# A change to a kernel

A Trainium2 kernel in Tile. Each change is traced through the code before it is run; then its result is given, and at the end why.

## The inputs

From the reference program:

~~~python
kernel_name = 'mk_adaln_ffn_d1_seqx_r4_e95f4a'
_drawn_inputs = setup_inputs
def setup_inputs(seed: int=0):
    np.random.seed(seed)
    _w = jnp.asarray
    def _rec_inputs():
        import jax
        import jax.numpy as jnp
        _rk = jax.random.key(seed)
        x = -7.109e-05 + 0.9999 * jax.random.normal(jax.random.fold_in(_rk, 1), (64, 64, 1024), jnp.float32)
        _lenS = 64 - jax.random.randint(jax.random.fold_in(_rk, 7), (64,), 0, max(1, 64 // 4) + 1, jnp.int32)
        _lenS2 = 64 - jax.random.randint(jax.random.fold_in(_rk, 8), (64,), 0, max(1, 64 // 4) + 1, jnp.int32)
        itok_B_0_15 = jax.random.randint(jax.random.fold_in(_rk, 11), (64,), 0, 16, jnp.int32)
        return (x, itok_B_0_15)
    x, itok_B_0_15 = _rec_inputs()
    def _L0_cond_setup():
        import jax, jax.numpy as jnp
        import numpy as np
        B, C, T = (64, 64, 1024)
        S, D = (16, 64)
        key = jax.random.key(seed)
        k1, k2, k3 = jax.random.split(key, 3)
        x = jax.random.normal(k1, (B, C, T), dtype=jnp.float32)
        condition = jax.random.randint(k2, (B,), 0, S, dtype=jnp.int64)
        bound = float(np.sqrt(6.0 / C))
        weights = jax.random.uniform(k3, (S, C, D), dtype=jnp.float32, minval=-bound, maxval=bound)
        return {'x': x, 'condition': condition, 'weights': weights}
    _L0_cond_all = _L0_cond_setup()
    _L0_cond_in = {k: v for k, v in _L0_cond_all.items() if k in ('weights',)}
    del _L0_cond_all
    def _L0_ffn_setup():
        import jax, jax.numpy as jnp
        import numpy as np
        BATCH, SEQ, D = (2, 512, 1024)
        K, TOPK, RANK = (64, 16, 16)
        ALPHA = 32.0
        SCALING = ALPHA / RANK
        key = jax.random.key(seed)
        k1, k2, k3, k4 = jax.random.split(key, 4)
        x = jax.random.normal(k1, (BATCH, SEQ, D), dtype=jnp.float32)
        A = jax.random.normal(k2, (K, RANK, D), dtype=jnp.float32) * 0.02
        B = jax.random.normal(k3, (K, D, RANK), dtype=jnp.float32) * 0.02
        Wr = jax.random.normal(k4, (K, D), dtype=jnp.float32) * 0.02
        return {'x': x, 'A': A, 'B': B, 'Wr': Wr}
    _L0_ffn_all = _L0_ffn_setup()
    _L0_ffn_in = {k: v for k, v in _L0_ffn_all.items() if k in ('A', 'B', 'Wr')}
    del _L0_ffn_all
    return {'x': x, 'itok_B_0_15': itok_B_0_15, 'L0_cond_weights': _L0_cond_in['weights'], 'L0_ffn_A': _L0_ffn_in['A'], 'L0_ffn_B': _L0_ffn_in['B'], 'L0_ffn_Wr': _L0_ffn_in['Wr']}
def setup_inputs(seed=0):
    import zlib
    import numpy as np
    out = dict(_drawn_inputs(seed))
    spreads = {}
    factors = {}
    for name, (base, spread) in spreads.items():
        noise = np.random.default_rng([zlib.crc32(name.encode()), seed]).standard_normal(out[name].shape)
        drawn = base * np.exp(spread * noise) if base else spread * noise
        out[name] = jnp.asarray(drawn.astype(out[name].dtype))
    for name, factor in factors.items():
        out[name] = (out[name] * factor).astype(out[name].dtype)
    return out
~~~

## The kernel

This version passes the check below.

~~~python
from contextlib import ExitStack
import concourse.bass as bass
import concourse.tile as tile
from concourse import mybir
from concourse.bass import ds, ts
from concourse.masks import make_identity
from concourse._compat import with_exitstack
F32 = mybir.dt.float32
I32 = mybir.dt.int32
AF = mybir.ActivationFunctionType
ALU = mybir.AluOpType
PSUM = bass.MemoryType.PSUM
P = 128
BANK = 512
TOPK = 16
SCALING = 2.0
TAKEN = -3.0e38
@with_exitstack
def kernel_body(
    ctx: ExitStack,
    tc: tile.TileContext,
    x: bass.AP,
    cond: bass.AP,
    cw: bass.AP,
    a_t: bass.AP,
    b_t: bass.AP,
    wr_t: bass.AP,
    out: bass.AP,
):
    nc = tc.nc
    N, T = x.shape
    B = cond.shape[1]
    C, D = N // B, cw.shape[1]
    KR = a_t.shape[1]
    K = wr_t.shape[1]
    R = KR // K
    NT = N // P
    TC = T // P
    RC = KR // P
    NH = KR // BANK
    NO = T // BANK
    KH = K // NH
    assert 2 * C == P and C == D and TC * D == BANK and TOPK == 16
    const = ctx.enter_context(tc.tile_pool(name="const", bufs=1))
    xp = ctx.enter_context(tc.tile_pool(name="xp", bufs=5))
    work = ctx.enter_context(tc.tile_pool(name="work", bufs=2))
    small = ctx.enter_context(tc.tile_pool(name="small", bufs=3))
    ps_y = ctx.enter_context(tc.tile_pool(name="ps_y", bufs=2, space=PSUM))
    ps_s = ctx.enter_context(tc.tile_pool(name="ps_s", bufs=1, space=PSUM))
    ps = ctx.enter_context(tc.tile_pool(name="ps", bufs=5, space=PSUM))
    cond_b = const.tile([P, B], I32)
    nc.sync.dma_start(cond_b, cond.to_broadcast([P, B]))
    row_i = const.tile([P, 1], I32)
    nc.gpsimd.iota(row_i, [[0, 1]], base=0, channel_multiplier=1)
    row = const.tile([P, 1], F32)
    nc.vector.tensor_copy(row[:C], row_i[:C])
    nc.vector.tensor_scalar(row[C:], row_i[C:], float(C), None, ALU.subtract)
    idx = const.tile([P, NT], I32)
    for j in range(2):
        h = slice(j * C, (j + 1) * C)
        nc.vector.tensor_scalar(
            idx[h],
            cond_b[h].rearrange("p (n j) -> p n j", j=2)[:, :, j],
            float(C),
            row[h],
            ALU.mult,
            ALU.add,
        )
    w_all = const.tile([P, NT, D], F32)
    def gather(i: int):
        nc.gpsimd.indirect_dma_start(
            out=w_all[:, i, :],
            out_offset=None,
            in_=cw,
            in_offset=bass.IndirectOffsetOnAxis(ap=idx[:, i : i + 1], axis=0),
        )
    xs = {}
    def load_x(i: int):
        xs[i] = xp.tile([P, T], F32, tag="x", name=f"x_{i}")
        nc.sync.dma_start(xs[i], x[ts(i, P), :])
    gather(0)
    load_x(0)
    ident = const.tile([P, P], F32)
    make_identity(nc, ident)
    wr_sb = const.tile([P, TC, K], F32)
    nc.scalar.dma_start(wr_sb, wr_t.rearrange("(c p) k -> p c k", p=P))
    load_x(1)
    a_sb, b_sb = [], []
    for c in range(TC):
        t = const.tile([P, KR], F32, name=f"a_{c}")
        (nc.sync if c % 2 else nc.scalar).dma_start(t, a_t[ts(c, P), :])
        a_sb.append(t)
    for c in range(RC):
        t = const.tile([P, T], F32, name=f"b_{c}")
        (nc.sync if c % 2 else nc.scalar).dma_start(t, b_t[ts(c, P), :])
        b_sb.append(t)
    load_x(2)
    for i in range(1, NT):
        gather(i)
    def condition(i: int):
        y_t = work.tile([P, TC, P], F32, tag="y_t", name=f"y_t_{i}")
        halves = [
            ps_y.tile([P, TC, D], F32, tag="y", name=f"y_{i}_{j}") for j in range(2)
        ]
        for c in range(TC):
            for j in range(2):
                h = slice(j * C, (j + 1) * C)
                nc.tensor.matmul(
                    halves[j][:, c, :],
                    lhsT=xs[i][h, ts(c, P)],
                    rhs=w_all[h, i, :],
                    start=True,
                    stop=True,
                )
        nc.vector.tensor_copy(y_t[:, :, 0:D], halves[0])
        nc.scalar.copy(y_t[:, :, D : 2 * D], halves[1])
        sc_ps = ps_s.tile([P, K], F32, tag="s", name=f"s_{i}")
        for c in range(TC):
            nc.tensor.matmul(
                sc_ps,
                lhsT=y_t[:, c, :],
                rhs=wr_sb[:, c, :],
                start=(c == 0),
                stop=(c == TC - 1),
            )
        return y_t, sc_ps
    def route(i: int, sc_ps):
        sc = small.tile([P, K], F32, tag="sc", name=f"sc_{i}")
        nc.vector.tensor_copy(sc, sc_ps)
        top = small.tile([P, 16], F32, tag="top", name=f"top_{i}")
        left = small.tile([P, K], F32, tag="left", name=f"left_{i}")
        left2 = small.tile([P, K], F32, tag="left2", name=f"left2_{i}")
        nc.vector.max(top[:, 0:8], sc)
        neg = small.tile([P, 1], F32, tag="neg", name=f"neg_{i}")
        nc.vector.tensor_scalar(neg, top[:, 0:1], -1.0, None, ALU.mult)
        e = small.tile([P, K], F32, tag="e", name=f"e_{i}")
        nc.scalar.activation(e, sc, AF.Exp, bias=neg, scale=1.0)
        nc.vector.match_replace(
            out=left, in_to_replace=top[:, 0:8], in_values=sc, imm_value=TAKEN
        )
        nc.vector.max(top[:, 8:16], left)
        nc.vector.match_replace(
            out=left2, in_to_replace=top[:, 8:16], in_values=left, imm_value=TAKEN
        )
        g = small.tile([P, K], F32, tag="g", name=f"g_{i}")
        total = small.tile([P, 1], F32, tag="total", name=f"total_{i}")
        nc.vector.scalar_tensor_tensor(
            g, left2, TAKEN, e, ALU.is_le, ALU.mult, accum_out=total
        )
        inv = small.tile([P, 1], F32, tag="inv", name=f"inv_{i}")
        nc.vector.reciprocal(inv, total)
        nc.vector.tensor_scalar(g, g, inv, None, ALU.mult)
        return g
    def experts_in(i: int, y_t, g):
        hs = [ps.tile([P, BANK], F32, tag="ps", name=f"h_{i}_{j}") for j in range(NH)]
        for c in range(TC):
            for j in range(NH):
                nc.tensor.matmul(
                    hs[j],
                    lhsT=y_t[:, c, :],
                    rhs=a_sb[c][:, ts(j, BANK)],
                    start=(c == 0),
                    stop=(c == TC - 1),
                )
        hg = work.tile([P, KR], F32, tag="hg", name=f"hg_{i}")
        for j in range(NH):
            nc.vector.tensor_tensor(
                hg[:, ts(j, BANK)].rearrange("p (k r) -> p k r", r=R),
                hs[j].rearrange("p (k r) -> p k r", r=R),
                g[:, ts(j, KH)].unsqueeze(2).to_broadcast([P, KH, R]),
                ALU.mult,
            )
        return hg
    def experts_out(i: int, hg):
        hg_t = work.tile([P, RC, P], F32, tag="hg_t", name=f"hg_t_{i}")
        per = BANK // P
        for q in range(RC // per):
            tp = ps.tile([P, per, P], F32, tag="ps", name=f"tp_{i}_{q}")
            for c in range(per):
                nc.tensor.transpose(tp[:, c, :], hg[:, ts(q * per + c, P)], ident)
            nc.scalar.copy(hg_t[:, ts(q, per), :], tp)
        os = [ps.tile([P, BANK], F32, tag="ps", name=f"o_{i}_{j}") for j in range(NO)]
        for c in range(RC):
            for j in range(NO):
                nc.tensor.matmul(
                    os[j],
                    lhsT=hg_t[:, c, :],
                    rhs=b_sb[c][:, ts(j, BANK)],
                    start=(c == 0),
                    stop=(c == RC - 1),
                )
        o_sb = work.tile([P, T], F32, tag="o_sb", name=f"o_sb_{i}")
        for j in range(NO):
            nc.vector.scalar_tensor_tensor(
                o_sb[:, ts(j, BANK)],
                os[j],
                SCALING,
                xs[i][:, ts(j, BANK)],
                ALU.mult,
                ALU.add,
            )
        nc.sync.dma_start(out[ts(i, P), :], o_sb)
    y_t, sc_ps = condition(0)
    g = route(0, sc_ps)
    for i in range(NT):
        if i + 3 < NT:
            load_x(i + 3)
        hg = experts_in(i, y_t, g)
        if i + 1 < NT:
            y_t, sc_ps = condition(i + 1)
            g = route(i + 1, sc_ps)
        experts_out(i, hg)
        xs.pop(i)
_OUT = (64, 64, 1024)
def kernel(x, itok_B_0_15, L0_cond_weights, L0_ffn_A, L0_ffn_B, L0_ffn_Wr):
    import numpy as np
    import concourse.bacc as bacc
    from concourse.bass_utils import run_bass_kernel_spmd
    B, C, T = x.shape
    K, R, _ = L0_ffn_A.shape
    laid = {
        "x": np.asarray(x).reshape(B * C, T),
        "cond": np.asarray(itok_B_0_15).reshape(1, B),
        "cw": np.asarray(L0_cond_weights).reshape(-1, L0_cond_weights.shape[2]),
        "a_t": np.asarray(L0_ffn_A).reshape(K * R, T).T,
        "b_t": np.asarray(L0_ffn_B).transpose(0, 2, 1).reshape(K * R, T),
        "wr_t": np.asarray(L0_ffn_Wr).T,
    }
    nc = bacc.Bacc("TRN2", target_bir_lowering=False, num_devices=1)
    arrays, args = {}, []
    for name, a in laid.items():
        a = np.ascontiguousarray(a)
        arrays[f"in_{name}_dram"] = a
        args.append(
            nc.dram_tensor(
                f"in_{name}_dram", a.shape, mybir.dt.from_np(a.dtype), kind="ExternalInput"
            ).ap()
        )
    out = nc.dram_tensor("out_dram", (B * C, T), F32, kind="ExternalOutput").ap()
    with tile.TileContext(nc) as tc:
        kernel_body(tc, *args, out)
    r = run_bass_kernel_spmd(nc, [arrays], core_ids=[0])
    return r.results[0]["out_dram"].reshape(_OUT)
~~~

## The check

Each version is built for the chip and then run in the instruction-level simulator with its race detector on. The run must end, and the outputs must be finite and agree with the reference within bounds. A version can fail by a data race, a semaphore race, a deadlock, NaN or inf, wrong values, a read of memory that it has not written, or a refusal by the build. The simulator fills memory that was never written with NaN and refuses most reads of bytes that still belong to an earlier tile. Tile gives a tile its slot at its first write; tiles of one tag take their slots in the order in which the code first writes them, while other ready work may be reordered; a deadlock over slots is found when the kernel is built.

## Change 1, to the kernel above

~~~diff
--- before.py
+++ after.py
@@ -15,11 +15,17 @@
 TOPK = 16
 SCALING = 2.0
 TAKEN = -3.0e38
+TPG = 4
+CH = 4
+HN = TPG * P // 2
+HALF = BANK // 2
+RING = 14
 @with_exitstack
 def kernel_body(
     ctx: ExitStack,
     tc: tile.TileContext,
     x: bass.AP,
+    x_t: bass.AP,
     cond: bass.AP,
     cw: bass.AP,
     a_t: bass.AP,
@@ -33,23 +39,62 @@
     C, D = N // B, cw.shape[1]
     KR = a_t.shape[1]
     K = wr_t.shape[1]
-    R = KR // K
     NT = N // P
-    TC = T // P
-    RC = KR // P
-    NH = KR // BANK
-    NO = T // BANK
-    KH = K // NH
-    assert 2 * C == P and C == D and TC * D == BANK and TOPK == 16
+    NG = NT // TPG
+    HT = T // 2
+    assert 2 * C == P and C == D and KR == T and HT == BANK == CH * P and TOPK == 16
+    assert 2 * K == P and NT % TPG == 0
     const = ctx.enter_context(tc.tile_pool(name="const", bufs=1))
-    xp = ctx.enter_context(tc.tile_pool(name="xp", bufs=5))
-    work = ctx.enter_context(tc.tile_pool(name="work", bufs=2))
-    small = ctx.enter_context(tc.tile_pool(name="small", bufs=3))
-    ps_y = ctx.enter_context(tc.tile_pool(name="ps_y", bufs=2, space=PSUM))
+    blocks = ctx.enter_context(tc.tile_pool(name="blocks", bufs=1))
+    extra = ctx.enter_context(tc.tile_pool(name="extra", bufs=3))
+    xp = ctx.enter_context(tc.tile_pool(name="xp", bufs=1))
+    small = ctx.enter_context(tc.tile_pool(name="small", bufs=2))
+    mp = ctx.enter_context(tc.tile_pool(name="mp", bufs=5))
+    rp = ctx.enter_context(tc.tile_pool(name="rp", bufs=4))
+    acc = ctx.enter_context(tc.tile_pool(name="acc", bufs=7, space=PSUM))
     ps_s = ctx.enter_context(tc.tile_pool(name="ps_s", bufs=1, space=PSUM))
-    ps = ctx.enter_context(tc.tile_pool(name="ps", bufs=5, space=PSUM))
+    ctx.enter_context(tc.manual_schedule())
+    apool = ctx.enter_context(tc.tile_pool(name="apool", bufs=1, side="right"))
+    first_group = ctx.enter_context(ExitStack())
+    bpool = first_group.enter_context(tc.tile_pool(name="bpool", bufs=1, side="right"))
+    bsum = first_group.enter_context(tc.tile_pool(name="bsum", bufs=3, side="right"))
+    def add(o, a, b):
+        nc.vector.tensor_tensor(o, a, b, ALU.add)
+    def sub(o, a, b):
+        nc.vector.tensor_tensor(o, a, b, ALU.subtract)
+    xq = {}
+    def load_x(g: int, i: int, j: int, parts: int = 1, then=()):
+        t = xq[g, i, j] = xp.tile([P, CH, HN], F32, tag=f"x{i}{j}", name=f"x_{g}_{i}{j}")
+        for k in range(parts):
+            s = ts(k, CH // parts)
+            nc.sync.dma_start(t[:, s, :], x_t[g, i, j][:, s, :])
+            for f in then[k : k + 1]:
+                f()
+    def block_of(src, r, c):
+        return src[ts(r, HT), ts(c, BANK)].rearrange("(c p) k -> p c k", p=P)
+    def load_block(name, src, r, c, pool):
+        t = pool.tile([P, CH, BANK], F32, name=name)
+        nc.sync.dma_start(t, block_of(src, r, c))
+        return t
     cond_b = const.tile([P, B], I32)
-    nc.sync.dma_start(cond_b, cond.to_broadcast([P, B]))
+    nc.scalar.dma_start(cond_b, cond.to_broadcast([P, B]))
+    a11 = apool.tile([P, CH, BANK], F32, name="a11")
+    def load_a11(k):
+        s = ts(k, CH // 2)
+        return lambda: nc.sync.dma_start(a11[:, s, :], block_of(a_t, 0, 0)[:, s, :])
+    load_x(0, 0, 0, 2, (load_a11(0), load_a11(1)))
+    load_x(0, 1, 0)
+    a21 = load_block("a21", a_t, 1, 0, apool)
+    load_x(0, 0, 1)
+    load_x(0, 1, 1)
+    a12 = load_block("a12", a_t, 0, 1, apool)
+    wr_sb = const.tile([P, 2 * CH, K], F32)
+    nc.sync.dma_start(wr_sb, wr_t.rearrange("(c p) k -> p c k", p=P))
+    a22 = load_block("a22", a_t, 1, 1, apool)
+    b12 = load_block("b12", b_t, 0, 1, bpool)
+    b22 = load_block("b22", b_t, 1, 1, bpool)
+    b11 = load_block("b11", b_t, 0, 0, bpool)
+    b21 = load_block("b21", b_t, 1, 0, bpool)
     row_i = const.tile([P, 1], I32)
     nc.gpsimd.iota(row_i, [[0, 1]], base=0, channel_multiplier=1)
     row = const.tile([P, 1], F32)
@@ -66,151 +111,574 @@
             ALU.mult,
             ALU.add,
         )
-    w_all = const.tile([P, NT, D], F32)
-    def gather(i: int):
-        nc.gpsimd.indirect_dma_start(
-            out=w_all[:, i, :],
-            out_offset=None,
-            in_=cw,
-            in_offset=bass.IndirectOffsetOnAxis(ap=idx[:, i : i + 1], axis=0),
-        )
-    xs = {}
-    def load_x(i: int):
-        xs[i] = xp.tile([P, T], F32, tag="x", name=f"x_{i}")
-        nc.sync.dma_start(xs[i], x[ts(i, P), :])
-    gather(0)
-    load_x(0)
     ident = const.tile([P, P], F32)
     make_identity(nc, ident)
-    wr_sb = const.tile([P, TC, K], F32)
-    nc.scalar.dma_start(wr_sb, wr_t.rearrange("(c p) k -> p c k", p=P))
-    load_x(1)
-    a_sb, b_sb = [], []
-    for c in range(TC):
-        t = const.tile([P, KR], F32, name=f"a_{c}")
-        (nc.sync if c % 2 else nc.scalar).dma_start(t, a_t[ts(c, P), :])
-        a_sb.append(t)
-    for c in range(RC):
-        t = const.tile([P, T], F32, name=f"b_{c}")
-        (nc.sync if c % 2 else nc.scalar).dma_start(t, b_t[ts(c, P), :])
-        b_sb.append(t)
-    load_x(2)
-    for i in range(1, NT):
-        gather(i)
-    def condition(i: int):
-        y_t = work.tile([P, TC, P], F32, tag="y_t", name=f"y_t_{i}")
-        halves = [
-            ps_y.tile([P, TC, D], F32, tag="y", name=f"y_{i}_{j}") for j in range(2)
+    two_i = const.tile([P, K], F32)
+    nc.vector.tensor_tensor(two_i, ident[:, 0:K], ident[:, K:P], ALU.add)
+    ws = {}
+    def gather(g: int):
+        w_st = small.tile([P, TPG, D], F32, tag="w_st", name=f"w_st_{g}")
+        for i in range(TPG):
+            n = g * TPG + i
+            nc.gpsimd.indirect_dma_start(
+                out=w_st[:, i, :],
+                out_offset=None,
+                in_=cw,
+                in_offset=bass.IndirectOffsetOnAxis(ap=idx[:, n : n + 1], axis=0),
+            )
+        ws[g] = w_st
+    gather(0)
+    hb = {
+        (i, j): blocks.tile([P, CH, HN], F32, name=f"hb{i}{j}") for i in range(2) for j in range(2)
+    }
+    gg = blocks.tile([P, TPG * P], F32, name="gg")
+    def scores_t(st):
+        g = st["g"]
+        s = ps_s.tile([P, 2, HN], F32, tag="s", name=f"st_{g}")
+        for h in range(2):
+            for c in range(2 * CH):
+                e = slice((c % 2) * K, (c % 2 + 1) * K)
+                nc.tensor.matmul(
+                    s[e, h, :],
+                    lhsT=wr_sb[:, c, :],
+                    rhs=xq[g, c // CH, h][:, c % CH, :],
+                    start=(h == 0 and c < 2),
+                    stop=(c >= 2 * CH - 2),
+                    skip_group_check=True,
+                )
+        st_sb = small.tile([P, 2 * HN], F32, tag="st_sb", name=f"st_sb_{g}", bufs=1)
+        nc.scalar.copy(st_sb, s.rearrange("p h n -> p (h n)"))
+        st["st"] = st_sb
+    def turn(st):
+        g = st["g"]
+        sp = ps_s.tile([P, TPG, K], F32, tag="s", name=f"sp_{g}")
+        for i in range(TPG):
+            nc.tensor.matmul(
+                sp[:, i, :], lhsT=st["st"][:, ts(i, P)], rhs=two_i, start=True, stop=True
+            )
+        zr = small.tile([P, TPG, K], F32, tag="zr", name=f"zr_{g}", bufs=1)
+        nc.scalar.copy(zr, sp)
+        st["zr"] = zr
+    def scores(st):
+        g = st["g"]
+        sw = ps_s.tile([P, TPG, K], F32, tag="s", name=f"sw_{g}")
+        for i in range(TPG):
+            for j in range(2):
+                r = slice(j * C, (j + 1) * C)
+                nc.tensor.matmul(
+                    sw[r, i, :], lhsT=ws[g][r, i, :], rhs=st["zr"][r, i, :], start=True, stop=True
+                )
+        scs = small.tile([P, TPG, K], F32, tag="sc", name=f"sc_{g}", bufs=1)
+        nc.scalar.copy(scs, sw)
+        st["sc"] = scs
+    def route_top(st):
+        g, scs = st["g"], st["sc"]
+        top = small.tile([P, TPG, 16], F32, tag="tops", name=f"tops_{g}", bufs=1)
+        neg = small.tile([P, TPG], F32, tag="negs", name=f"negs_{g}", bufs=1)
+        e = small.tile([P, TPG, K], F32, tag="es", name=f"es_{g}", bufs=1)
+        total = small.tile([P, TPG], F32, tag="totals", name=f"totals_{g}", bufs=1)
+        inv = small.tile([P, TPG], F32, tag="invs", name=f"invs_{g}", bufs=1)
+        for i in range(TPG):
+            nc.vector.max(top[:, i, 0:8], scs[:, i, :])
+        nc.vector.tensor_scalar(neg, top[:, :, 0], -1.0, None, ALU.mult)
+        st.update(top=top, neg=neg, e=e, total=total, inv=inv)
+    def exps(st, *tiles):
+        for i in tiles:
+            nc.scalar.activation(
+                st["e"][:, i, :],
+                st["sc"][:, i, :],
+                AF.Exp,
+                bias=st["neg"][:, i : i + 1],
+                scale=1.0,
+            )
+    def rest(st, *tiles):
+        g, top, e, total, inv = (st[k] for k in ("g", "top", "e", "total", "inv"))
+        for i in tiles:
+            left = small.tile([P, K], F32, tag="left", name=f"left_{g}_{i}", bufs=1)
+            left2 = small.tile([P, K], F32, tag="left2", name=f"left2_{g}_{i}", bufs=1)
+            nc.vector.match_replace(
+                out=left,
+                in_to_replace=top[:, i, 0:8],
+                in_values=st["sc"][:, i, :],
+                imm_value=TAKEN,
+            )
+            nc.vector.max(top[:, i, 8:16], left)
+            nc.vector.match_replace(
+                out=left2, in_to_replace=top[:, i, 8:16], in_values=left, imm_value=TAKEN
+            )
+            nc.vector.scalar_tensor_tensor(
+                e[:, i, :],
+                left2,
+                TAKEN,
+                e[:, i, :],
+                ALU.is_le,
+                ALU.mult,
+                accum_out=total[:, i : i + 1],
+            )
+            if i + 1 == TPG:
+                nc.vector.reciprocal(inv, total)
+                nc.vector.tensor_scalar(inv, inv, SCALING, None, ALU.mult)
+    def scaled(st):
+        st["g2"] = []
+        for i in range(TPG):
+            g2 = small.tile([P, 2, K], F32, tag=f"g2_{i}", name=f"g2_{st['g']}_{i}", bufs=1)
+            nc.scalar.activation(
+                g2,
+                st["e"][:, i, :].unsqueeze(1).to_broadcast([P, 2, K]),
+                AF.Copy,
+                scale=st["inv"][:, i : i + 1],
+            )
+            st["g2"].append(g2)
+    def gates(st):
+        gp = ps_s.tile([P, TPG, P], F32, tag="s", name=f"gp_{st['g']}")
+        for i in range(TPG):
+            nc.tensor.transpose(gp[:, i, :], st["g2"][i].rearrange("p a k -> p (a k)"), ident)
+        nc.scalar.copy(gg.rearrange("p (i n) -> p i n", n=P), gp)
+    def gated(st, i, j):
+        g, z = st["g"], st["z"].pop((i, j))
+        zp = [acc.tile([P, CH, 2, D], F32, tag="acc", name=f"zp_{g}_{i}{j}_{b}") for b in range(2)]
+        for c in range(CH):
+            for s in range(2):
+                for b in range(2):
+                    r = slice(b * C, (b + 1) * C)
+                    for e in range(2):
+                        nc.tensor.matmul(
+                            zp[b][e * D : (e + 1) * D, c, s, :],
+                            lhsT=z[r, s, ds(c * P + e * D, D)],
+                            rhs=ws[g][r, 2 * i + s, :],
+                            start=True,
+                            stop=True,
+                        )
+        def tokens(t):
+            return t.rearrange("p c (s b d) -> p c s b d", s=2, b=2)
+        g_ij = tokens(gg[:, ts(i, HN)].unsqueeze(1).to_broadcast([P, CH, HN]))
+        for b in range(2):
+            nc.vector.tensor_tensor(
+                tokens(hb[j, i])[:, :, :, b, :], zp[b], g_ij[:, :, :, b, :], ALU.mult
+            )
+    def left_sums(l):
+        l11, l12, l21, l22 = l[0, 0], l[1, 0], l[0, 1], l[1, 1]
+        ops = {"p1": l11, "p2": l12, "p4": l22}
+        def tile_of(p):
+            ops[p] = extra.tile([P, CH, HN], F32, tag="ex", name=f"sum_{p}")
+            return ops[p]
+        def s3():
+            sub(l21, l11, l21)
+            ops["p7"] = l21
+        def s2():
+            sub(tile_of("p6"), l22, ops["p7"])
+        def s1():
+            add(tile_of("p5"), ops["p6"], l11)
+        def s4():
+            sub(tile_of("p3"), l12, ops["p6"])
+        def s1_s2():
+            add(tile_of("p5"), l21, l22)
+            sub(tile_of("p6"), ops["p5"], l11)
+        return ops, {"s1": s1, "s2": s2, "s3": s3, "s4": s4, "s1_s2": s1_s2}
+    LEAVES = ("p1", "p2", "p3", "p6", "p4", "p7", "p5")
+    STAY = ("p1", "p2", "p3", "p5")
+    RAW = ("p1", "p2", "p3")
+    PARENTS = ("p1", "p2", "p4", "p6", "p7", "p5", "p3")
+    def quads(t, w):
+        return [[t[:, 2 * i : 2 * i + 2, ts(j, w)] for j in range(2)] for i in range(2)]
+    leaf_d = {}
+    for k in "ho":
+        for j in PARENTS:
+            for p in LEAVES:
+                if k == "o" or p not in STAY:
+                    leaf_d[k, j, p] = tc.dram_tile([P, 2, HALF], F32, name=f"{k}_{j}_{p}")
+    for j, (r, c) in {"p1": (0, 0), "p2": (1, 0), "p3": (1, 1)}.items():
+        (q11, _), (q21, q22) = quads(block_of(b_t, r, c), HALF)
+        leaf_d.update({("o", j, "p1"): q11, ("o", j, "p2"): q21, ("o", j, "p3"): q22})
+    def leaf_steps(k, j, block, pool):
+        (q11, q12), (q21, q22) = quads(block, HALF)
+        made = {}
+        def raw():
+            for t, p in ((q11, "p1"), (q21, "p2"), (q22, "p3")):
+                nc.sync.dma_start(leaf_d[k, j, p], t)
+        def step(op_, p, a, b):
+            def f():
+                made[p] = pool.tile([P, 2, HALF], F32, tag="leaf", name=f"{k}s_{j}_{p}")
+                op_(made[p], *(made[v] if isinstance(v, str) else v for v in (a, b)))
+                nc.sync.dma_start(leaf_d[k, j, p], made[p])
+            return f
+        if k == "o":
+            steps = [
+                step(sub, "p5", q12, q11),
+                step(sub, "p6", q22, "p5"),
+                step(sub, "p4", q21, "p6"),
+                step(sub, "p7", q22, q12),
+            ]
+            return steps if j in RAW else [raw] + steps
+        stay.update({(k, j, "p1"): q11, (k, j, "p2"): q21, (k, j, "p3"): q22, (k, j, "p5"): q12})
+        return [
+            step(sub, "p7", q22, q12),
+            lambda: sub(q12, q12, q11),
+            step(sub, "p6", q22, q12),
+            step(sub, "p4", q21, "p6"),
         ]
-        for c in range(TC):
-            for j in range(2):
-                h = slice(j * C, (j + 1) * C)
+    parents, to_fetch, ring, stay = [], [], [], {}
+    def order_of_use():
+        for n in range(len(parents) + 1):
+            for p in LEAVES:
+                m = n - 1 if p in ("p3", "p4") else n
+                if 0 <= m < len(parents):
+                    par = parents[m]
+                    if par["level"] == 2 and (par["kind"] == "o" or p not in STAY):
+                        to_fetch.append((par["kind"], par["j"], p))
+    def fetch():
+        if to_fetch:
+            key = to_fetch.pop(0)
+            t = pools["bp"].tile([P, 2, HALF], F32, tag="b", name="l{}_{}_{}".format(*key))
+            nc.sync.dma_start(t, leaf_d[key])
+            ring.append((key, t))
+    def weights(k, j, p):
+        if (k, j, p) in stay:
+            return stay[k, j, p]
+        key, t = ring.pop(0)
+        assert key == (k, j, p)
+        return t
+    pools = {}
+    def parent(kind, st, j, level, left, whole, done):
+        g = st["g"]
+        par = {"kind": kind, "g": g, "j": j, "level": level, "done": done}
+        def begin():
+            m = mp.tile([P, 2, BANK], F32, tag="m", name=f"m_{g}_{kind}_{j}")
+            q = [[m[:, i, ts(k, HALF)] for k in range(2)] for i in range(2)]
+            par.update(m=m, q=q, bank={}, val={})
+        def half(s):
+            b = par["bank"][s] = acc.tile(
+                [P, BANK], F32, tag="acc", name=f"{kind}_{g}_{j}_{s}"
+            )
+            for c in range(CH):
+                piece(s, c)
+            nc.scalar.copy(par["m"][:, s, :], b)
+        def piece(s, c):
+            nc.tensor.matmul(
+                par["bank"][s],
+                lhsT=left()[j][:, c, ts(s, P)],
+                rhs=whole[j][:, c, :],
+                start=c == 0,
+                stop=c == CH - 1,
+                skip_group_check=True,
+            )
+        def both():
+            for s in range(2):
+                par["bank"][s] = acc.tile([P, BANK], F32, tag="acc", name=f"{kind}_{g}_{j}_{s}")
+            for c in range(CH):
+                for s in range(2):
+                    piece(s, c)
+            for s in range(2):
+                nc.scalar.copy(par["m"][:, s, :], par["bank"][s])
+        def prepare():
+            lp = pools["lp"]
+            t1, t2, t3, t4 = (
+                lp.tile([P, 2, P], F32, tag=n, name=f"l_{n}") for n in ("t1", "t2", "t3", "t4")
+            )
+            (l11, l21), (l12, l22) = quads(left()[j], P)
+            add(t1, l21, l22)
+            sub(t2, t1, l11)
+            sub(t3, l11, l21)
+            sub(t4, l12, t2)
+            par["leaf"] = dict(p1=l11, p2=l12, p3=t4, p4=l22, p5=t1, p6=t2, p7=t3)
+        def mm(bank, p, first):
+            w, v = weights(kind, j, p), par["leaf"][p]
+            for c in range(2):
                 nc.tensor.matmul(
-                    halves[j][:, c, :],
-                    lhsT=xs[i][h, ts(c, P)],
-                    rhs=w_all[h, i, :],
-                    start=True,
-                    stop=True,
+                    bank,
+                    lhsT=v[:, c, :],
+                    rhs=w[:, c, :],
+                    start=first and c == 0,
+                    stop=c == 1,
+                    skip_group_check=True,
                 )
-        nc.vector.tensor_copy(y_t[:, :, 0:D], halves[0])
-        nc.scalar.copy(y_t[:, :, D : 2 * D], halves[1])
-        sc_ps = ps_s.tile([P, K], F32, tag="s", name=f"s_{i}")
-        for c in range(TC):
-            nc.tensor.matmul(
-                sc_ps,
-                lhsT=y_t[:, c, :],
-                rhs=wr_sb[:, c, :],
-                start=(c == 0),
-                stop=(c == TC - 1),
-            )
-        return y_t, sc_ps
-    def route(i: int, sc_ps):
-        sc = small.tile([P, K], F32, tag="sc", name=f"sc_{i}")
-        nc.vector.tensor_copy(sc, sc_ps)
-        top = small.tile([P, 16], F32, tag="top", name=f"top_{i}")
-        left = small.tile([P, K], F32, tag="left", name=f"left_{i}")
-        left2 = small.tile([P, K], F32, tag="left2", name=f"left2_{i}")
-        nc.vector.max(top[:, 0:8], sc)
-        neg = small.tile([P, 1], F32, tag="neg", name=f"neg_{i}")
-        nc.vector.tensor_scalar(neg, top[:, 0:1], -1.0, None, ALU.mult)
-        e = small.tile([P, K], F32, tag="e", name=f"e_{i}")
-        nc.scalar.activation(e, sc, AF.Exp, bias=neg, scale=1.0)
-        nc.vector.match_replace(
-            out=left, in_to_replace=top[:, 0:8], in_values=sc, imm_value=TAKEN
-        )
-        nc.vector.max(top[:, 8:16], left)
-        nc.vector.match_replace(
-            out=left2, in_to_replace=top[:, 8:16], in_values=left, imm_value=TAKEN
-        )
-        g = small.tile([P, K], F32, tag="g", name=f"g_{i}")
-        total = small.tile([P, 1], F32, tag="total", name=f"total_{i}")
-        nc.vector.scalar_tensor_tensor(
-            g, left2, TAKEN, e, ALU.is_le, ALU.mult, accum_out=total
-        )
-        inv = small.tile([P, 1], F32, tag="inv", name=f"inv_{i}")
-        nc.vector.reciprocal(inv, total)
-        nc.vector.tensor_scalar(g, g, inv, None, ALU.mult)
-        return g
-    def experts_in(i: int, y_t, g):
-        hs = [ps.tile([P, BANK], F32, tag="ps", name=f"h_{i}_{j}") for j in range(NH)]
-        for c in range(TC):
-            for j in range(NH):
-                nc.tensor.matmul(
-                    hs[j],
-                    lhsT=y_t[:, c, :],
-                    rhs=a_sb[c][:, ts(j, BANK)],
-                    start=(c == 0),
-                    stop=(c == TC - 1),
+            if (kind, j, p) not in stay:
+                fetch()
+        par.update(begin=begin, half=half, both=both, prepare=prepare, mm=mm)
+        return par
+    def run(par, before, after, hooks):
+        two = par and par["level"] == 2
+        tail = before and before["level"] == 2
+        def bank(n):
+            par["bank"][n] = acc.tile(
+                [P, HALF], F32, tag="acc", name=f"{par['kind']}_{par['g']}_{par['j']}_{n}"
+            )
+            return par["bank"][n]
+        def copied(n):
+            par["val"][n] = pools["lt"].tile([P, HALF], F32, tag=n, name=f"l_{n}")
+            nc.scalar.copy(par["val"][n], par["bank"]["x"])
+        def part(pr, i, j, n, v):
+            add(pr["q"][i][j], pr["bank"][n], pr["val"][v])
+        def third():
+            before["mm"](before["bank"]["x"], "p3", False)
+            nc.scalar.copy(before["q"][0][1], before["bank"]["x"])
+        def fourth():
+            before["mm"](before["bank"]["w"], "p4", False)
+            part(before, 1, 0, "w", "a")
+        if par:
+            par["begin"]()
+        if two:
+            par["mm"](bank("x"), "p1", True)
+            copied("r1")
+            par["mm"](bank("y"), "p2", True)
+            part(par, 0, 0, "y", "r1")
+        elif par and hooks["both"]:
+            par["both"]()
+        elif par:
+            par["half"](0)
+        if tail:
+            third()
+        if two:
+            par["mm"](par["bank"]["x"], "p6", False)
+            copied("a")
+        if tail:
+            fourth()
+        for f in hooks["mid"]:
+            f()
+        if after and after["level"] == 2:
+            after["prepare"]()
+        if two:
+            par["mm"](bank("w"), "p7", True)
+            par["mm"](par["bank"]["x"], "p5", False)
+            copied("b")
+            part(par, 1, 1, "w", "b")
+        elif par and not hooks["both"]:
+            par["half"](1)
+        if before:
+            before["done"](before["m"])
+        for f in hooks["end"]:
+            f()
+    def z_parents(st, order, levels, whole):
+        st["z"] = {}
+        held, m_ = set(), {}
+        def done(j):
+            def f(m):
+                m_[j] = m
+                held.add(j)
+                if j == "p2":
+                    add(m, m, m_["p1"])
+                    st["z"][0, 0] = m
+                elif j == "p6":
+                    add(m_["p1"], m_["p1"], m)
+                elif j == "p3":
+                    add(m_["p1"], m_["p1"], m)
+                    st["z"][0, 1] = m_["p1"]
+                if j == "p7":
+                    assert "p6" in held
+                    add(m, m, m_["p1"])
+                if {"p7", "p4"} <= held and (1, 0) not in held:
+                    held.add((1, 0))
+                    add(m_["p4"], m_["p4"], m_["p7"])
+                    st["z"][1, 0] = m_["p4"]
+                if {"p7", "p4", "p5"} <= held and (1, 1) not in held:
+                    held.add((1, 1))
+                    add(m_["p7"], m_["p7"], m_["p5"])
+                    st["z"][1, 1] = m_["p7"]
+                    add(m_["p1"], m_["p1"], m_["p5"])
+            return f
+        return [
+            parent("h", st, j, n, lambda: st["x_ops"], whole, done(j))
+            for j, n in zip(order, levels)
+        ]
+    def load_res(st):
+        g = st["g"]
+        st["os"] = {}
+        for i, j in ((0, 0), (1, 0), (1, 1), (0, 1)):
+            o = st["os"][i, j] = rp.tile([P, 2, BANK], F32, tag="o", name=f"o_{g}_{i}{j}")
+            nc.sync.dma_start(
+                o,
+                x[ds((g * TPG + 2 * i) * P, 2 * P), ts(j, BANK)].rearrange("(s p) t -> p s t", p=P),
+            )
+    def o_parents(st, order, levels, whole):
+        g = st["g"]
+        m_ = {}
+        def into(i, j, t, last=False):
+            o = st["os"][i, j]
+            add(o, o, t)
+            if last:
+                nc.sync.dma_start(
+                    out[ds((g * TPG + 2 * i) * P, 2 * P), ts(j, BANK)].rearrange(
+                        "(s p) t -> p s t", p=P
+                    ),
+                    o,
                 )
-        hg = work.tile([P, KR], F32, tag="hg", name=f"hg_{i}")
-        for j in range(NH):
-            nc.vector.tensor_tensor(
-                hg[:, ts(j, BANK)].rearrange("p (k r) -> p k r", r=R),
-                hs[j].rearrange("p (k r) -> p k r", r=R),
-                g[:, ts(j, KH)].unsqueeze(2).to_broadcast([P, KH, R]),
-                ALU.mult,
-            )
-        return hg
-    def experts_out(i: int, hg):
-        hg_t = work.tile([P, RC, P], F32, tag="hg_t", name=f"hg_t_{i}")
-        per = BANK // P
-        for q in range(RC // per):
-            tp = ps.tile([P, per, P], F32, tag="ps", name=f"tp_{i}_{q}")
-            for c in range(per):
-                nc.tensor.transpose(tp[:, c, :], hg[:, ts(q * per + c, P)], ident)
-            nc.scalar.copy(hg_t[:, ts(q, per), :], tp)
-        os = [ps.tile([P, BANK], F32, tag="ps", name=f"o_{i}_{j}") for j in range(NO)]
-        for c in range(RC):
-            for j in range(NO):
-                nc.tensor.matmul(
-                    os[j],
-                    lhsT=hg_t[:, c, :],
-                    rhs=b_sb[c][:, ts(j, BANK)],
-                    start=(c == 0),
-                    stop=(c == RC - 1),
-                )
-        o_sb = work.tile([P, T], F32, tag="o_sb", name=f"o_sb_{i}")
-        for j in range(NO):
-            nc.vector.scalar_tensor_tensor(
-                o_sb[:, ts(j, BANK)],
-                os[j],
-                SCALING,
-                xs[i][:, ts(j, BANK)],
-                ALU.mult,
-                ALU.add,
-            )
-        nc.sync.dma_start(out[ts(i, P), :], o_sb)
-    y_t, sc_ps = condition(0)
-    g = route(0, sc_ps)
-    for i in range(NT):
-        if i + 3 < NT:
-            load_x(i + 3)
-        hg = experts_in(i, y_t, g)
-        if i + 1 < NT:
-            y_t, sc_ps = condition(i + 1)
-            g = route(i + 1, sc_ps)
-        experts_out(i, hg)
-        xs.pop(i)
+        def done(j):
+            def f(m):
+                m_[j] = m
+                if j == "p1":
+                    into(0, 0, m)
+                elif j == "p2":
+                    into(0, 0, m, True)
+                elif j == "p6":
+                    add(m_["p1"], m_["p1"], m)
+                    into(1, 0, m_["p1"], {"p7", "p4"} <= m_.keys())
+                elif j == "p4":
+                    into(1, 0, m, {"p7", "p6"} <= m_.keys())
+                elif j == "p7":
+                    into(1, 1, m)
+                    into(1, 0, m, {"p4", "p6"} <= m_.keys())
+                elif j == "p5":
+                    assert {"p6", "p7"} <= m_.keys()
+                    add(m, m, m_["p1"])
+                    into(1, 1, m, True)
+                    into(0, 1, m)
+                else:
+                    assert "p5" in m_
+                    into(0, 1, m, True)
+            return f
+        return [
+            parent("o", st, j, n, lambda: st["h_ops"], whole, done(j))
+            for j, n in zip(order, levels)
+        ]
+    at2 = apool.tile([P, CH, BANK], F32, name="at2")
+    at3 = apool.tile([P, CH, BANK], F32, name="at3")
+    at4 = apool.tile([P, CH, BANK], F32, name="at4")
+    ar = {"p1": a11, "p2": a21, "p3": a22, "p4": at4, "p5": a12, "p6": at2, "p7": at3}
+    bt2 = bpool.tile([P, CH, BANK], F32, name="bt2")
+    bt3 = bpool.tile([P, CH, BANK], F32, name="bt3")
+    br = {"p1": b11, "p2": b21, "p3": b22, "p4": b21, "p5": b12, "p6": bt2, "p7": bt3}
+    sts = [{"g": g} for g in range(NG)]
+    H0 = ("p1", "p2", "p5", "p6", "p7", "p4", "p3")
+    O0 = ("p1", "p2", "p7", "p6", "p4", "p5", "p3")
+    for st in sts:
+        first = st["g"] == 0
+        st["h"] = len(parents)
+        lv = {0: (1,) * 7, 1: (1, 1, 1, 1, 2, 2, 2)}.get(st["g"], (2,) * 7)
+        parents += z_parents(st, H0 if first else PARENTS, lv, ar)
+        st["o"] = len(parents)
+        lv = (1,) * 7 if first else (2,) * 7
+        parents += o_parents(st, O0 if first else PARENTS, lv, br)
+    order_of_use()
+    hooks = [{"mid": [], "end": [], "both": False} for _ in parents]
+    hooks.append({"mid": [], "end": [], "both": False})
+    hooks[0]["both"] = True
+    def at(n, when, f, *args):
+        hooks[n][when].append(lambda: f(*args))
+    def x_operands(st):
+        l = {(i, j): xq[st["g"], i, j] for i in range(2) for j in range(2)}
+        st["x_ops"], st["x_sums"] = left_sums(l)
+    def h_operands(st):
+        st["h_ops"], st["h_sums"] = left_sums(hb)
+    def sums(st, which, *steps):
+        for s in steps:
+            st[which][s]()
+    def a_sums(which):
+        t1, t2, t3, t4 = a12, at2, at3, at4
+        if which == 1:
+            sub(t1, a12, a11)
+        elif which == 2:
+            sub(t2, a22, t1)
+        elif which == 3:
+            sub(t3, t2, a11)
+        else:
+            sub(t4, a21, t2)
+    def b_sums(which):
+        if which == 1:
+            sub(b12, b12, b11)
+        elif which == 2:
+            sub(bt2, b22, b12)
+        elif which == 3:
+            sub(bt3, bt2, b11)
+        else:
+            sub(b21, b21, bt2)
+    def steps_of(lst, n):
+        for _ in range(n):
+            if lst:
+                lst.pop(0)()
+    b_steps = [
+        f for j in ("p2", "p1", "p3", "p5", "p6", "p7", "p4") for f in leaf_steps("o", j, br[j], bsum)
+    ]
+    def a_leaf(j):
+        for f in leaf_steps("h", j, ar[j], pools["al"]):
+            f()
+    def second_level():
+        first_group.close()
+        for n, b in (("bp", RING), ("lp", 2), ("lt", 2), ("al", 3)):
+            pools[n] = ctx.enter_context(tc.tile_pool(name=n, bufs=b, reuse_waits="tile"))
+    def first_fetches():
+        for _ in range(RING):
+            fetch()
+    st, nxt = sts[0], sts[1]
+    h, o = st["h"], st["o"]
+    x_operands(st)
+    a_sums(1)
+    sums(st, "x_sums", "s1_s2")
+    a_sums(2)
+    at(h + 1, "mid", a_sums, 3)
+    at(h + 1, "end", scores_t, st)
+    at(h + 1, "end", sums, st, "x_sums", "s3")
+    at(h + 2, "mid", turn, st)
+    at(h + 2, "mid", a_sums, 4)
+    at(h + 2, "end", scores, st)
+    at(h + 3, "mid", route_top, st)
+    at(h + 3, "mid", sums, st, "x_sums", "s4")
+    at(h + 3, "end", exps, st, 0, 1, 2, 3)
+    at(h + 4, "mid", rest, st, 0, 1, 2, 3)
+    at(h + 4, "end", scaled, st)
+    at(h + 4, "end", b_sums, 1)
+    at(h + 5, "mid", gates, st)
+    at(h + 5, "mid", gated, st, 0, 0)
+    at(h + 5, "end", b_sums, 2)
+    at(h + 6, "mid", b_sums, 3)
+    at(h + 6, "end", steps_of, b_steps, 4)
+    at(h + 6, "end", h_operands, st)
+    at(o, "mid", gated, st, 1, 0)
+    at(o, "end", gated, st, 1, 1)
+    at(o + 1, "mid", gated, st, 0, 1)
+    at(o + 1, "mid", sums, st, "h_sums", "s3", "s2")
+    at(o + 1, "end", steps_of, b_steps, 3)
+    at(o + 2, "mid", b_sums, 4)
+    at(o + 2, "mid", sums, st, "h_sums", "s1")
+    at(o + 3, "mid", sums, st, "h_sums", "s4")
+    for k, n in ((o + 2, 2), (o + 3, 4), (o + 4, 5), (o + 5, 4), (o + 6, 99)):
+        at(k, "end", steps_of, b_steps, n)
+    for st in sts:
+        g, h, o = st["g"], st["h"], st["o"]
+        nxt = sts[g + 1] if g + 1 < NG else None
+        if g:
+            at(h + 0, "mid", sums, st, "x_sums", "s3")
+            at(h + 0, "end", sums, st, "x_sums", "s2")
+            at(h + 1, "end", sums, st, "x_sums", "s1")
+            at(h + 2, "end", sums, st, "x_sums", "s4")
+            at(h + 0, "mid", rest, st, 2, 3)
+            at(h + 1, "end", scaled, st)
+            at(h + 2, "mid", gates, st)
+            at(h + 3, "mid", gated, st, 0, 0)
+            at(h + 6, "mid", h_operands, st)
+            at(h + 6, "mid", gated, st, 1, 0)
+            at(o + 0, "mid", gated, st, 1, 1)
+            at(o + 1, "mid", gated, st, 0, 1)
+            at(o + 1, "end", sums, st, "h_sums", "s3", "s2")
+            at(o + 2, "end", sums, st, "h_sums", "s1")
+            at(o + 3, "end", sums, st, "h_sums", "s4")
+        at(h + 2, "mid", load_res, st)
+        if g == 1:
+            at(h + 0, "mid", a_leaf, "p7")
+            at(h + 0, "end", a_leaf, "p5")
+            at(h + 1, "mid", a_leaf, "p3")
+            at(h + 1, "end", first_fetches)
+            at(h + 2, "mid", a_leaf, "p1")
+            at(h + 3, "mid", a_leaf, "p2")
+            at(h + 4, "end", a_leaf, "p4")
+            at(h + 5, "end", a_leaf, "p6")
+        if nxt:
+            at(h + 1, "mid", gather, g + 1)
+            for i, j in ((0, 0), (1, 0), (0, 1), (1, 1)):
+                at(o, "end", load_x, g + 1, i, j)
+            at(o + 2, "mid", x_operands, nxt)
+            at(o + 2, "mid", scores_t, nxt)
+            at(o + 3, "mid", turn, nxt)
+            at(o + 4, "mid", scores, nxt)
+            at(o + 4, "end", route_top, nxt)
+            at(o + 5, "mid", exps, nxt, 0, 1)
+            at(o + 5, "end", exps, nxt, 2, 3)
+            at(o + 6, "mid", rest, nxt, 0, 1)
+    for n, par in enumerate(parents):
+        if n == sts[1]["h"]:
+            second_level()
+        after = parents[n + 1] if n + 1 < len(parents) else None
+        run(par, parents[n - 1] if n else None, after, hooks[n])
+    run(None, parents[-1], None, hooks[-1])
 _OUT = (64, 64, 1024)
 def kernel(x, itok_B_0_15, L0_cond_weights, L0_ffn_A, L0_ffn_B, L0_ffn_Wr):
     import numpy as np
@@ -218,12 +686,14 @@
     from concourse.bass_utils import run_bass_kernel_spmd
     B, C, T = x.shape
     K, R, _ = L0_ffn_A.shape
+    rows = np.asarray(x).reshape(B * C, T)
     laid = {
-        "x": np.asarray(x).reshape(B * C, T),
+        "x": rows,
+        "x_t": rows.reshape(-1, 2, HN, 2, CH, P).transpose(0, 3, 1, 5, 4, 2),
         "cond": np.asarray(itok_B_0_15).reshape(1, B),
         "cw": np.asarray(L0_cond_weights).reshape(-1, L0_cond_weights.shape[2]),
-        "a_t": np.asarray(L0_ffn_A).reshape(K * R, T).T,
-        "b_t": np.asarray(L0_ffn_B).transpose(0, 2, 1).reshape(K * R, T),
+        "a_t": np.asarray(L0_ffn_A).transpose(2, 1, 0).reshape(T, R * K),
+        "b_t": np.asarray(L0_ffn_B).transpose(2, 0, 1).reshape(R * K, T),
         "wr_t": np.asarray(L0_ffn_Wr).T,
     }
     nc = bacc.Bacc("TRN2", target_bir_lowering=False, num_devices=1)
~~~

### Trace

1. The hunks in order.
 - Constants: adds `TPG=4`, `CH=4`, `HN=256`, `HALF=256`, `RING=14`.
 - Arguments: adds `x_t`.
 - Pools: new SBUF pools, `acc` with 7 banks, `ps_s` with 1 bank, and `manual_schedule`. `apool`, `bpool` and `bsum` go on the right side.
 - Loads: x quarters per group, plus blocks of A and B.
 - Routing: `scores_t`, `turn`, `scores`, `route_top`, `exps`, `rest`, `scaled`, `gates`, for four tiles at a time.
 - `gated`: writes the four `hb` tiles.
 - Products: a seven-product scheme (`left_sums`, `a_sums`, `b_sums`), two levels deep, with leaves kept in DRAM and a fetch ring.
 - `run` and the `hooks` table set the order. The host code relays `x_t`, `a_t`, `b_t`.

2. SBUF in bytes per partition.
 - const: 256+2048+32+32+128+512+256 = 3264. blocks: 4·4096+2048 = 18432. extra: 12288. xp: 16384.
 - small: 2048+2048+1024+1024+256+32+1024+64+512+2048 = 10080. mp: 20480. rp: 16384.
 - Left side total: 97312. apool: 7·8192 = 57344. bpool: 6·8192 = 49152. bsum: 6144.
 - The sum is 209952. The Trainium skill's SBUF page gives about 208 KiB usable, so the first phase fits by about 2,900.
 - After `first_group.close()` the new pools take 28672+8192+6144+6144 = 49152, for 203808 in all.
 - PSUM uses 7+1 banks, and each tile is at most 2 KiB.

3. Is the seven-product algebra right? `p5`=A21+A22, `p6`=`p5`−A11, `p7`=A11−A21, `p3`=A12−`p6`. On the right: T1=a12−a11, T2=a22−T1, T3=T2−a11=a22−a12, T4=a21−T2. In `done`, C11=M1+M2, U2=M1+M6, C21=U2+M7+M4, C22=U2+M7+M5, C12=U2+M5+M3. The sign of T4 matches `add(m_["p4"], m_["p4"], m_["p7"])`. The algebra holds.

4. Can the `mp` slots run out? Group 0 goes p1, p2, p5, p6, p7, p4, p3. At index 5 p6 is spent (its `done` ran in trip 4), leaving p1, p2, p5, p7, p4: five. At index 6 p2 was read by `gated(0,0)` in trip 5, leaving p1, p5, p7, p4, p3: five. At index 7 p5 is spent, leaving p1, p7, p4, p3 and the new tile: five. A free slot exists on each trip.

5. Does the fetch order match use? `run` issues p1, p2, the previous parent's p3, p6, the previous parent's p4, p7, p5. `LEAVES` has the same order, with m=n−1 for p3 and p4. The first 14 keys need the h leaves of p7, p5 and p3. These are made at h+0 and h+1 "mid", before `first_fetches` at h+1 "end". The `assert key == (k, j, p)` is met.

6. In-place changes: `b_sums(4)` overwrites `b21` at o+2 "mid", after parent p2 at o+1 and after the four p2 leaf steps at h+6 "end". `a_leaf("p1")` at h+2 changes `a11` after its level-one parent at h+0. The x sum `s3` overwrites quarter (0,1) after `scores_t` has been issued. These orders hold.

7. Who writes each `hb` tile before its first read? `gated(st, i, j)` writes `tokens(hb[j, i])`. So (0,0) writes `hb[0,0]`, (1,0) writes `hb[0,1]`, (1,1) writes `hb[1,1]`, and (0,1) writes `hb[1,0]`.

8. The readers go through `left_sums(hb)`: `l11, l12, l21, l22 = l[0, 0], l[1, 0], l[0, 1], l[1, 1]`, with `"p2": l12`. So the second product reads `hb[1,0]`, whose only writer is `gated(0,1)`. Is the index convention perhaps transposed? The host's `transpose(0, 3, 1, 5, 4, 2)` makes x's first index the contraction half and its second the token half. In `gated`, `ws[g][r, 2 * i + s, :]` makes i the token half, so `hb[j,i]` has the same convention. The reading stands.

9. Group 0: h=0, o=7. `O0` puts p2 at index 8. In `run(8)`, `both` is False and the level is 1, so `par["half"](0)` comes first. It issues `lhsT=left()[j][:, c, ts(s, P)]`, which reads `hb[1,0][:, 0..3, 0:128]`. Only afterwards does `for f in hooks["mid"]` run, and `at(o + 1, "mid", gated, st, 0, 1)` sits there. The four matmuls of `half(0)` therefore read `hb[1,0]` with no earlier write anywhere.

10. Could that `gated` have run earlier? Its `z[0,1]` is set in `done("p3")`, called at the close of `run(7)`. The hooks of index 7 hold only `gated(1,0)` in "mid" and `gated(1,1)` in "end". No other line writes `hb[1,0]`. In traced order the write comes after the read, so dependency tracking would order it as a write after a read and supplies no data.

11. Later groups: `PARENTS` also places p2 second. Its `prepare` runs in `run(o)` after "mid", while `gated(0,1)` is at o+1 "mid". There `t1..t4` come from the previous group's `hb[1,0]`, which would give wrong finite values. That is met later than group 0's read.

12. Other places, briefly. `scores_t` starts the bank once on each half (`h == 0 and c < 2`), at output partitions 0–63 and 64–127. The PSUM page has the clear act on bank × quadrants, so the h=1 columns find their bits clear and overwrite. The `extra` ring of three turns over only after the tail uses. `gg` is rewritten at h+2, after its last read at o+1.

13. Ranking: the read of `hb[1,0]` at parent index 8 is certain on every schedule and precedes the stale reads of later groups. The tile has no written bytes, or not even a slot, at that point. The forecast is a refused read of never-written memory.

Verdict before the run: it reads memory that it has not written, or goes out of bounds (chance of passing: 4 in 100).

### Result

The version read memory that it had not written, or went out of bounds.

~~~text
RuntimeError: Attempt to read data for sbuf tensor hb10_153 (id: 28) accessed memory that's uninitialized
~~~

## Trying a fix

Step 9 found this: `hb10_153` (id: 28) is `hb[1,0]`, which parent index 8 reads in `half(0)` before the "mid" hook `gated(0,1)`. Step 11's later-group slip remains: `PARENTS` makes p2 prepare from `hb[1,0]` one trip before its write. Both places are mended.

~~~diff
--- before.py
+++ after.py
@@ -541,4 +541,5 @@
     H0 = ("p1", "p2", "p5", "p6", "p7", "p4", "p3")
     O0 = ("p1", "p2", "p7", "p6", "p4", "p5", "p3")
+    O1 = ("p1", "p4", "p2", "p6", "p7", "p5", "p3")
     for st in sts:
         first = st["g"] == 0
@@ -548,5 +549,5 @@
         st["o"] = len(parents)
         lv = (1,) * 7 if first else (2,) * 7
-        parents += o_parents(st, O0 if first else PARENTS, lv, br)
+        parents += o_parents(st, O0 if first else O1, lv, br)
     order_of_use()
     hooks = [{"mid": [], "end": [], "both": False} for _ in parents]
@@ -625,5 +626,5 @@
     at(o, "mid", gated, st, 1, 0)
     at(o, "end", gated, st, 1, 1)
-    at(o + 1, "mid", gated, st, 0, 1)
+    at(o, "end", gated, st, 0, 1)
     at(o + 1, "mid", sums, st, "h_sums", "s3", "s2")
     at(o + 1, "end", steps_of, b_steps, 3)
~~~

In group 0, `done("p3")` fills `z[0,1]` just before the o "end" hooks, so `hb[1,0]` is written before trip 8. In later groups p4 prepares after `gated(1,1)`, and p2 after `gated(0,1)` at o+1. The `mp` tiles live no longer, and the fetch list follows the new order, its first 14 keys unchanged. The main risk is a second fault beyond trip 8, hidden so far. Chance of passing: 85 in 100.

The patched version passed the check.

The run confirms that the patched version passes the check; it was not run on a chip. The patch cures the fault. In group 0 `gated(1,1)` and `gated(0,1)` now both come before `half(0)` of trip 8. That product reads what `gated(0,1)` writes, so only `gated(1,1)` could come after it. Putting `gated(1,1)` at o+1 "mid", ahead of `s2`, with `gated(0,1)` at o "end", is another mend of group 0 that the code allows. No run tested `O1` alone, so its need rests on the code.

## Why change 1 failed

The deciding rule, that a read needs an earlier write of those bytes, comes from the check and the message; the order comes from the code. Tile orders conflicting accesses as the code issues them. Before the change, `experts_out` issued `nc.scalar.copy` into `hg_t` ahead of the matmuls that read it.

A chip would be harmed too (not run): the code makes TensorE multiply whatever bytes lie there, giving wrong output blocks.

The trace in hindsight. The forecast was right. Steps 7 to 10 decided it. Step 10 has one false statement: "The hooks of index 7 hold only `gated(1,0)` in "mid" and `gated(1,1)` in "end"". The loop over `sts` also adds four `load_x` calls to "end" at index 7; none writes `hb[1,0]`, so the conclusion stands. Step 5 is incomplete: nine of the first 14 keys are `h` leaves of `p7`, `p5` and `p3`, and the other five are `o` leaves of `p1`, which lie in `b_t` or were written during group 0, so its conclusion is unchanged.

Recounted, the space totals of 209952 and 203808 bytes, the algebra, the `mp` counts of five and the indices hold. Step 11's second fault was not run by itself. The patched version lacks it, because with `O1` the `prepare` of `p2` comes in `run(o+1)`, after the "mid" hook that writes the tile.

To carry over. When products are scheduled through hook tables, list for each operand tile the hook and trip of each of its writers, and compare them with the trip, and the exact point inside it, where the product, or its `prepare`, first reads the tile. Do this for the first group and for the later groups separately.
